# A change to a kernel

A Trainium2 kernel in raw Bass. Each change is traced through the code before it is run; then its result is given, and at the end why.

## The inputs

From the reference program:

~~~python
kernel_name = 'mk_macaron_d2_jaxref_r8_be6ae6'
~~~

The reference program's inputs, by name, type and shape:

~~~text
L0_attn_x: float32 [16, 512, 128]
L0_attn_WQ: float32 [128, 128]
L0_attn_WK: float32 [128, 128]
L0_attn_WV: float32 [128, 128]
L0_ffn_Wg: float32 [128, 8]
L0_ffn_bg: float32 [8]
L0_ffn_W1: float32 [8, 128, 512]
L0_ffn_b1: float32 [8, 512]
L0_ffn_W2: float32 [8, 512, 128]
L0_ffn_b2: float32 [8, 128]
L1_attn_W_in: float32 [512, 128]
L1_attn_conv_w1: float32 [256, 4]
L1_attn_conv_b1: float32 [256]
L1_attn_conv_w2: float32 [256, 4]
L1_attn_conv_b2: float32 [256]
L1_attn_conv_gates: float32 [2]
L1_attn_W_x: float32 [96, 256]
L1_attn_W_dt: float32 [256, 64]
L1_attn_b_dt: float32 [256]
L1_attn_A_log: float32 [256, 16]
L1_attn_D_param: float32 [256]
L1_attn_W_out: float32 [128, 256]
L1_ffn_gate_w: float32 [128, 8]
L1_ffn_w1: float32 [8, 128, 512]
L1_ffn_b1: float32 [8, 512]
L1_ffn_w2: float32 [8, 512, 128]
L1_ffn_b2: float32 [8, 128]
L1_ffn_gamma: float32 [128]
L1_ffn_beta: float32 [128]
~~~

## The kernel

This version passes the check below. Parts that the changes do not touch are left out, as marked.

~~~python
import concourse.bass as bass
from concourse import mybir
from contextlib import ExitStack
F32 = mybir.dt.float32
BF16 = mybir.dt.bfloat16
I32 = mybir.dt.int32
U32 = mybir.dt.uint32
ALU = mybir.AluOpType
ACT = mybir.ActivationFunctionType
AX = mybir.AxisListType
P = 128
BATCH, SEQ, D = 16, 512, 128
TOKENS = BATCH * SEQ
TILES = TOKENS // P
SEQ_TILES = SEQ // P
EXPERTS, TOPK, HIDDEN = 8, 2, 512
FT = HIDDEN // P
BLOCK = 256
BANK = 512
# ... lines 20 to 24 left out
ROW = D + 1 + TOPK
NOWHERE = TOPK * TOKENS
SPREAD = BLOCK // P
# ... lines 28 to 37 left out
INNER, STATES, RANK, TAPS = 256, 16, 64, 4
DT = INNER // P
PAD = 2 * (TAPS - 1)
class Chain:
    def __init__(self, eng, sem):
        self.eng, self.sem, self.n, self.base = eng, sem, 0, None
    def turn(self, i, per, turns):
        self.base, self.start, self.per, self.turns = i * per, self.n, per, turns
    def leave(self):
        assert self.n - self.start == self.per, (self.n - self.start, self.per)
        self.n = self.start + self.per * self.turns
        self.base = None
    def link(self, ins):
# ... lines 51 to 54 left out
        self.eng.wait_ge(self.sem, at if self.base is None else self.base + at)
    def __call__(self, ins):
        straight(self.link(ins))
def straight(*parts):
    for part in parts:
        for _ in part:
            pass
def then(*parts):
    for part in parts:
        yield from part
def weave(*parts):
    parts = list(parts)
    while parts:
# ... lines 68 to 73 stand in the diff
    def __init__(self, nc, name):
        self.nc, self.name, self.ctx, self.sems = nc, name, ExitStack(), []
    def sem(self, n):
        self.sems.append(self.nc.alloc_semaphore(f"{self.name}_{n}"))
        return self.sems[-1]
    def sb(self, n, shape, dtype=F32):
        return self.ctx.enter_context(self.nc.sbuf_tensor(f"{self.name}_{n}", shape, dtype))
# ... lines 81 to 94 left out
def sequences(eng, body, chain=None, links=0, steps=BATCH, tail=1):
    turns = (steps - 3 - tail) // 2
# ... lines 97 to 107 left out
class Norm:
    def __init__(self, st, k, name, double=False, tiles=SEQ_TILES, cut=None):
        self.k, self.w, self.cut = k, 2 if double else 1, cut or (lambda s: (s * tiles, tiles))
        self.asked, self.logged, self.rooted, self.begun = (st.sem(f"{name}_{n}") for n in ("asked", "logged", "rooted", "begun"))
        self.stats = st.sb(f"{name}_stats", [P, tiles, 6])
        self.scaled = st.sem(f"{name}_scaled")
        self.mean, self.odd, self.var, self.shift, self.back = (st.sb(f"{name}_{n}", [P, tiles]) for n in ("mean", "odd", "var", "shift", "back"))
        self.shifted, self.root, self.newton, self.rstd = (st.sb(f"{name}_{n}", [P, self.w, tiles]) for n in ("shifted", "root", "newton", "rstd"))
# ... lines 116 to 126 left out
        yield from chain.link(nc.vector.scalar_tensor_tensor(out=o, in0=o, scalar=0.25, in1=o, op0=ALU.mult, op1=ALU.mult))
        yield from chain.link(nc.vector.scalar_tensor_tensor(out=v, in0=v, scalar=1.0 / D, in1=o, op0=ALU.mult, op1=ALU.add))
        last = nc.vector.tensor_scalar(w[:, 0, :], v, EPS, None, ALU.add)
# ... lines 130 to 132 left out
    def act_root(self, nc, act, s):
        T = self.cut(s)[1]
        act.wait_ge(self.asked, s + 1)
        nc.scalar.activation(self.root[:, :, 0:T], self.shifted[:, :, 0:T], ACT.Ln).then_inc(self.logged, 1)
        act.wait_ge(self.logged, s + 1)
        nc.scalar.activation(self.root[:, :, 0:T], self.root[:, :, 0:T], ACT.Exp, scale=-0.5).then_inc(self.rooted, 1)
    def dve_finish(self, nc, dve, chain, s):
        T = self.cut(s)[1]
        root, newton, shifted, rstd = (v[:, :, 0:T] for v in (self.root, self.newton, self.shifted, self.rstd))
        dve.wait_ge(self.rooted, s + 1)
        yield from chain.link(nc.vector.scalar_tensor_tensor(out=newton, in0=root, scalar=-0.5, in1=root, op0=ALU.mult, op1=ALU.mult))
        yield from chain.link(nc.vector.tensor_tensor(newton, newton, shifted, ALU.mult))
        yield from chain.link(nc.vector.scalar_tensor_tensor(out=rstd, in0=newton, scalar=1.5, in1=root, op0=ALU.add, op1=ALU.mult))
# ... lines 146 to 148 left out
    def act_apply(self, nc, act, out, s):
        t0, T = self.cut(s)
        act.wait_ge(self.scaled, s + 1)
        for j in range(T):
            last = nc.scalar.activation(out[:, j, 0:D], rows_of(self.k.X, t0 + j), ACT.Identity, bias=self.shift[:, j:j + 1], scale=self.rstd[:, self.w - 1, j:j + 1])
        return last
class Router:
    def __init__(self, st, k, first, psT, psL, psP, sizes=None):
        self.k, self.first, self.psT, self.psL, self.psP = k, first, psT, psL, psP
        self.sizes, self.whole = sizes, sizes is not None
        T = self.tiles = max(sizes) if sizes else SEQ_TILES
        places = [P, 1, TILES] if sizes else [P, 2, T]
        self.norm = Norm(st, k, "r", double=not first, tiles=T, cut=self.cut)
        self.normed, self.flipped, self.turned, self.scored, self.centred = map(st.sem, ("r_normed", "r_flipped", "r_turned", "r_scored", "r_centred"))
        self.exped, self.chosen, self.placed, self.rowed, self.taken = map(st.sem, ("r_exped", "r_chosen", "r_placed", "r_rowed", "r_taken"))
        self.scattered = [st.sem(f"r_scattered{i}") for i in range(1 if self.whole else 2)]
        self.zeroed, self.tabled = st.sem("r_zeroed"), st.sem("r_tabled")
        self.xn = st.sb("r_xn", places + [ROW])
# ... lines 167 to 173 left out
        self.run = st.sb("r_run", [P, TOPK * EXPERTS])
# ... lines 175 to 193 left out
        last = n.dve_scales(nc, s)
# ... lines 195 to 208 left out
    def pe_1a(self, nc, pe, s, b):
        psT, xn = self.psT(b), self.rows(s, b)
        pe.wait_ge(self.normed, s + 1)
        for j in range(self.cut(s)[1]):
            last = nc.tensor.transpose(psT[:, j * P:(j + 1) * P], xn[:, j, 0:D], self.k.ident[:, :])
        last.then_inc(self.flipped, 1)
    def pe_1b(self, nc, pe, s, b):
        psL = self.psL(b)
        pe.wait_ge(self.turned, s + 1)
        for j in range(self.cut(s)[1]):
            last = nc.tensor.matmul(psL[:, j * EXPERTS:(j + 1) * EXPERTS], self.xnT[:, j * P:(j + 1) * P], self.k.gate_w[:, 0 if self.first else 1, :], start=True, stop=True)
        last.then_inc(self.scored, 1)
# ... lines 221 to 240 left out
    def act_2(self, nc, act, s):
        T = self.cut(s)[1]
        act.wait_ge(self.centred, s + 1)
        nc.scalar.activation(self.prob[:, 0:T, :], self.L[:, 0:T, :], ACT.Exp).then_inc(self.exped, 1)
# ... lines 245 to 283 left out
    def links(self):
        return (3, 2, 11 + 2, 3) if self.first else (3 + 1, 1, 11 + 2, 3)
    def pool_start(self, pool):
        self.last_row = pool.to_reg(DUMP - 1)
    def pool(self, pool, s, b):
        for i in range(self.copies(s)):
            self.pool_one(pool, s, b, i)
    def pool_one(self, pool, s, b, i):
        if i == 0:
            pool.wait_ge(self.rowed, s + 1)
            pool.sem_inc(self.taken, 1)
        pool.indirect_dma_start(out=self.k.xslots[:, :], out_offset=bass.IndirectOffsetOnAxis(ap=self.ids(s, b)[:, i:i + 1].bitcast(U32), axis=0),
                                in_=self.rows(s, b)[:, i // 2, :], in_offset=None, bounds_check=self.last_row, oob_is_err=False).then_inc(self.scattered[0 if self.whole else b], 16)
# ... lines 297 to 299 left out
        n1, start, length, nblk, end, before, ones = (st.sb(f"r_{n}", [P, E]) for n in names)
# ... lines 301 to 368 left out
    def __init__(self, st, k, source, tiles=SEQ_TILES, cut=None):
        self.k, self.source, self.cut = k, source, cut or (lambda s: (s * tiles, tiles))
        self.arrived = [st.sem(f"t_arrived{i}") for i in range(2)]
        self.taken, self.summed = st.sem("t_taken"), st.sem("t_summed")
        self.store = st.sb("t_rows", [P, 2, tiles, TOPK * D])
# ... lines 374 to 401 left out
STEPS = [SEQ_TILES, SEQ_TILES] + [2 * SEQ_TILES] * (TILES // SEQ_TILES // 2 - 1)
def route_stage(nc, k, name, source, first, x=None, here=(), blank=(), w=None):
    with Stage(nc, name) as st:
        st.sems.extend(here)
        psT, psL, psP = st.pb("psT", [P, 2 * SEQ_TILES * P]), st.pb("psL", [P, 2, BANK]), st.pb("psP", [P, BANK])
        R = Router(st, k, first, lambda b: psT[:, :], lambda b: psL[:, b % 2, :], lambda b: psP[:, :], STEPS)
        G = Take(st, k, source, max(STEPS), R.cut) if source is not None else None
        psG = st.pb("psG", [P, 2 * SEQ_TILES * D]) if G else None
        empty = st.sb("empty", [P, SPREAD * ROW])
        blanked, linked, cleared, loaded, gated, exped = map(st.sem, ("blanked", "linked", "cleared", "loaded", "gated", "exped"))
        if blank:
            nothing = st.sb("nothing", [P, BLOCK])
        if w:
            tap, gmax = st.sb("tap", [P, 2, TAPS, INNER]), st.sb("gmax", [P, 1])
        last = len(STEPS) - 1
        block = st.block()
        @block.vector
        def _(dve):
# ... lines 420 to 424 left out
            def stats(s):
                if G:
                    G.dve_sum(nc, dve, s, psG)
                else:
                    dve.wait_ge(here[s], 16)
                straight(R.norm.dve_stats(nc, chain, s))
# ... lines 431 to 441 left out
            if w:
                dve.wait_ge(loaded, 7 * 16)
                for c in range(2):
                    for t in range(TAPS):
                        nc.vector.tensor_tensor(k.Wtap[:, c, t, :], k.Win[:, 0:INNER], tap[:, c, t, :], ALU.mult)
                for dt in range(DT):
                    nc.vector.tensor_scalar(k.diag[:, dt, :], k.ident[:, :], k.col[:, dt, 3:4], None, ALU.mult)
                chain(nc.vector.tensor_reduce(gmax[:, :], k.gates[:, :], AX.X, ALU.max))
                nc.vector.tensor_scalar(k.gates[:, :], k.gates[:, :], gmax[:, :], None, ALU.subtract).then_inc(gated, 1)
# ... lines 451 to 457 stand in the diff
            act.preload_act_table_set("natural_log_exp_and_others")
            def head(s):
                R.norm.act_root(nc, act, s)
# ... lines 461 to 514 left out
        G = Take(st, k, source)
        linked, added, saved = st.sem("linked"), st.sem("added"), st.sem("saved")
# ... lines 517 to 539 left out
        loaded, zeroed, cleared = map(st.sem, ("loaded", "zeroed", "cleared"))
        empty = st.sb("empty", [P, SPREAD * ROW])
# ... lines 542 to 577 left out
        sem, sb, pb = st.sem, st.sb, st.pb
# ... lines 579 to 581 left out
        x_flipped, xT_ready, h_summed, h_ready, y_summed, y_biased, y_ready, weighed, g_ready, sent = map(
            sem, ("x_flipped", "xT_ready", "h_summed", "h_ready", "y_summed", "y_biased", "y_ready", "weighed", "g_ready", "sent"))
# ... lines 584 to 589 left out
        H = sb("H", [P, 2, FT, BLOCK])
        yr = sb("yr", [P, RING, SPREAD, D])
        psX = pb("psX", [P, BANK])
        psH = pb("psH", [P, FT, BANK])
        psY = pb("psY", [P, 2, BANK])
# ... lines 595 to 700 left out
def attention_stage(nc, k, wqkv, source):
    with Stage(nc, "att") as st:
        sem, sb, pb = st.sem, st.sb, st.pb
        w_ready, linked, normed, flipped, turned, q_summed, k_summed, v_summed, qk_ready, v_ready = map(
            sem, ("w_ready", "linked", "normed", "flipped", "turned", "q_summed", "k_summed", "v_summed", "qk_ready", "v_ready"))
        scored, topped, exped, p_flipped, p_turned, summed, added, holed, cleared = map(
            sem, ("scored", "topped", "exped", "p_flipped", "p_turned", "summed", "added", "holed", "cleared"))
        W = sb("W", [P, 3, P])
        xn = sb("xn", [P, 4, D])
# ... lines 710 to 713 left out
        top, ntop, total, inv = (sb(n, [P, SEQ_TILES]) for n in ("top", "ntop", "total", "inv"))
        empty = sb("empty", [P, SPREAD * ROW])
# ... lines 716 to 718 left out
        psR = pb("psR", [P, SEQ])
        G = Take(st, k, source)
        N = Norm(st, k, "n")
        R = Router(st, k, True, lambda b: psT[:, :], lambda b: psR[:, 0:4 * EXPERTS], lambda b: psR[:, 256:])
# ... lines 723 to 730 left out
        there = lambda s, d: not isinstance(s, int) or 0 <= s + d < BATCH
        positive = lambda count: not isinstance(count, int) or count > 0
# ... lines 733 to 735 left out
            def body(s, b, turn, first, last):
                if there(s, -2):
                    R.pool(pool, s - 2, b)
# ... lines 739 to 840 left out
            def normal(s):
                N.act_apply(nc, act, xn, s).then_inc(normed, 1)
# ... lines 843 to 911 left out
        def _(dve):
# ... lines 913 to 915 left out
            def stats(s, b, turn):
                yield from G.dve(nc, dve, chain, s, b, turn)
                yield from N.dve_stats(nc, chain, s)
            def normalize(s):
                yield from N.dve_finish(nc, dve, chain, s)
                N.dve_scales(nc, s).then_inc(N.scaled, 1)
# ... lines 922 to 931 left out
            def finish(s, i):
# ... lines 933 to 942 left out
            def body(s, b, turn, first, last):
                before, ahead, older = there(s, -1), there(s, 2), there(s, -2)
# ... lines 945 to 953 left out
            sequences(dve, body, chain, 2 * (3 * ST + 2 + 4 + 3 + 4 + sum(R.links())), tail=3)
            s, b = BATCH - 1, 1
            straight(finish(s, 2), R.dve_2a(nc, dve, chain, s - 1, 0), finish(s, 3))
            weave(R.dve_2b(nc, dve, chain, s - 1, 0), renormalize(s))
# ... lines 958 to 969 stand in the diff
        absv, soft = pre[:, 0:DT, :], pre[:, DT:, :]
        zs, xc, delta = (sb(n, [P, 2, DT, SEQ]) for n in ("zs", "xc", "delta"))
        low = sb("low", [RANK + 2 * STATES, SEQ])
        v, rest = sb("v", [P, DT, SEQ]), sb("rest", [P, DT, SEQ])
        RA, RH, RP = 4, 4, 4
        dA, H, HC = (sb(n, [P, r, DT, SEQ]) for n, r in (("dA", RA), ("H", RH), ("HC", RP)))
        ST, NB = SEQ_TILES, STATES
        SKIP = 9
        CHUNK, SLOTS = 2, 4
        CHUNKS = STATES // CHUNK
        BC = sb("BC", [P, SLOTS, 2, CHUNK, SEQ])
        empty = dA[:, 0, :, :].rearrange("p a t -> p (a t)")[:, 0:SPREAD * ROW]
        psA, psX, ux = pb("psA", [P, SEQ]), pb("psX", [P, DT, SEQ]), pb("ux", [P, DT, SEQ])
        psR, psY = pb("psR", [P, SEQ]), pb("psY", [P, DT, SEQ])
# ... lines 984 to 1013 stand in the diff
                sp.wait_ge(low_ready, s + 1)
                sp.dma_start(k.bc_rows[b], low[RANK:, :]).then_inc(rows_out, 16)
                sp.wait_ge(rows_out, s * 16 + 16)
                both = k.bc_rows[b].rearrange("(a k n) t -> a k n t", a=1, k=2)
                for c in range(CHUNKS):
                    if s > 0 or c >= SLOTS:
                        sp.wait_ge(hc_ready, s * NB + (c - SLOTS + 1) * CHUNK)
                    sp.dma_start(BC[:, c % SLOTS, :, :, :], both[:, :, c * CHUNK:(c + 1) * CHUNK, :].to_broadcast([P, 2, CHUNK, SEQ])).then_inc(bc_ready[c % SLOTS], 16)
                if s + 3 < BATCH:
                    G.load(sp, s + 3)
            for s in range(3):
                G.load(sp, s)
            for s in range(BATCH):
                spread(s, s % 2)
# ... lines 1028 to 1056 stand in the diff
            def steps(s, dt):
                if dt == 0:
                    pe.wait_ge(low_ready, s + 1)
# ... lines 1060 to 1157 stand in the diff
                    act.wait_ge(dt_summed, s * DT + dt + 1)
                    nc.scalar.activation(absv[:, dt, :], psA[:, :], ACT.Abs, bias=col[:, dt, 2:3]).then_inc(abs_ready, 1)
                    nc.scalar.activation(v[:, dt, :], psA[:, :], ACT.Relu, bias=col[:, dt, 2:3]).then_inc(v_half if dt == 0 else v_ready, 1)
                act.wait_ge(abs_ready, s * DT + DT)
                nc.scalar.activation(soft, absv, ACT.Exp, scale=-1.0).then_inc(u_ready, 1)
                act.wait_ge(u_ready, s + 1)
                nc.scalar.activation(rest[:, :, :], soft, ACT.Identity, bias=1.0).then_inc(one_ready, 1)
# ... lines 1165 to 1347 stand in the diff
    with ExitStack() as ctx:
        sb = lambda n, s, t=F32: ctx.enter_context(nc.sbuf_tensor(n, s, t))
        k.X = sb("X", [P, TILES, D])
        k.ident = sb("ident", [P, P])
        k.ident_bf = sb("ident_bf", [P, P], BF16)
        k.before = sb("before", [P, P], BF16)
        k.causal = sb("causal", [P, P], BF16)
        k.ones = sb("ones", [P, P], BF16)
        k.small = sb("small", [P, SMALL])
# ... lines 1357 to 1359 left out
        k.token, k.slot = sb("token", [P, TILES]), sb("slot", [P, SPREAD])
        k.pad_row = sb("pad_row", [P, EXPERTS], I32)
        k.middle = sb("middle", [P, NBLK])
# ... lines 1363 to 1368 stand in the diff
        k.xslots = nc.dram_tensor("xslots", [DUMP + BLOCK, ROW], F32, kind="Internal").ap()
        back = {n: nc.dram_tensor(f"{n}_back", [NOWHERE, D], F32, kind="Internal").ap() for n in "abcd"}
        here = [nc.alloc_semaphore(f"x_here{i}") for i in range(len(STEPS))]
# ... lines 1372 to 1382 left out
def kernel(**inputs):
# ... lines 1384 to 1420 left out
    for name, v in arrays.items():
        v = np.ascontiguousarray(v)
        given[f"in_{name}"] = v
        args.append(nc.dram_tensor(f"in_{name}", v.shape, mybir.dt.from_np(v.dtype), kind="ExternalInput").ap())
    args.append(nc.dram_tensor("out", (TOKENS, D), F32, kind="ExternalOutput").ap())
    macaron_kernel(nc, *args)
    return run(nc, [given], core_ids=[0]).results[0]["out"].reshape(BATCH, SEQ, D)
~~~

## The check

Each version is built for the chip and then run in the instruction-level simulator with its race detector on. The run must end, and the outputs must be finite and agree with the reference within bounds. A version can fail by a data race, a semaphore race, a deadlock, NaN or inf, wrong values, a read of memory that it has not written, or a refusal by the build. The simulator fills memory that was never written with NaN and refuses most reads of bytes that still belong to an earlier tile. The race detector takes semaphore waits and drains, with what follows from them, as order. Queue order serves between TensorE's matmuls and transposes, except in the row-tile case below; on another engine it does not order a compute instruction's write after an earlier compute instruction's read, whatever the distance. It also counts as data races, when nothing orders them, two engines on one PSUM bank and 32-partition quadrant, reads included; two matmuls from different row tiles of one tiling mode into one bank and quadrant; and two Pool instructions in which different Q7 cores both read or both write the same 16 partitions, the cores being counted from each operand's start partition. A wait on an engine's compute instruction covers its earlier compute instructions. Most reads of SBUF or PSUM bytes last written under another tensor's name are refused, padding included.

## Change 1, to the kernel above

~~~diff
--- before.py
+++ after.py
@@ -68,6 +68,19 @@
         for part in list(parts):
             if next(part, parts) is parts:
                 parts.remove(part)
+class Between:
+    def __init__(self):
+        self.parts = []
+    def begin(self, part):
+        if next(part, self) is not self:
+            self.parts.append(part)
+    def step(self):
+        for part in list(self.parts):
+            if next(part, self) is self:
+                self.parts.remove(part)
+    def finish(self):
+        while self.parts:
+            self.step()
 class Core:
     pass
 class Stage:
@@ -451,7 +464,9 @@
                 dve.wait_ge(exped, 2)
                 chain(nc.vector.tensor_reduce(gmax[:, :], k.gates[:, :], AX.X, ALU.add))
                 chain(nc.vector.reciprocal(gmax[:, :], gmax[:, :]))
-                nc.vector.tensor_scalar(k.gates[:, :], k.gates[:, :], gmax[:, :], None, ALU.mult)
+                chain(nc.vector.tensor_scalar(k.gates[:, :], k.gates[:, :], gmax[:, :], None, ALU.mult))
+                for c in range(2):
+                    nc.vector.tensor_scalar(k.mixer[:, c, :], k.ident[:, :], k.gates[:, c:c + 1], None, ALU.mult)
                 nc.vector.tensor_scalar(k.A[:, :, :], k.A[:, :, :], -1.0, None, ALU.mult)
         @block.scalar
         def _(act):
@@ -958,12 +973,10 @@
             weave(R.dve_2c(nc, dve, chain, s - 1, 0), R.dve_0(nc, dve, chain, s, b, s // 2))
             straight(R.dve_2a(nc, dve, chain, s, b), R.dve_2b(nc, dve, chain, s, b), R.dve_2c(nc, dve, chain, s, b))
             R.dve_tables(nc, dve, chain, st)
-CONV_STEPS = {1: 0, 2: 1, 3: 2, 4: 3, 5: 4, 6: 5}
-EMPTY_STEPS = {n + 1: g for n, g in CONV_STEPS.items()}
 def scan_stage(nc, k, source):
     with Stage(nc, "ssm") as st:
         sem, sb, pb = st.sem, st.sb, st.pb
-        Win, Wtap, Wx, Wdt, Wout, col, gates, A, diag = k.Win, k.Wtap, k.Wx, k.Wdt, k.Wout, k.col, k.gates, k.A, k.diag
+        Win, Wtap, Wx, Wdt, Wout, col, A, diag, mixer = k.Win, k.Wtap, k.Wx, k.Wdt, k.Wout, k.col, k.A, k.diag, k.mixer
         xn = sb("xn", [P, 4, D])
         hT = sb("hT", [P, PAD + SEQ])
         pre = sb("pre", [P, 2 * DT, SEQ])
@@ -984,30 +997,19 @@
         bc_ready, rows_out = [sem(f"bc_ready{i}") for i in range(SLOTS)], sem("rows_out")
         G, N = Take(st, k, source), Norm(st, k, "n")
         R = Router(st, k, False, lambda b: psR[:, :], lambda b: psR[:, 0:4 * EXPERTS], lambda b: psR[:, 256:])
-        (linked, setup, normed, flipped, turned, fronted, emptied, silu_done, halved, mixed, projected, low_ready, one_ready, dt_summed, v_ready,
-         abs_ready, u_ready, l_ready, delta_ready, ux_ready) = map(sem, "linked setup normed flipped turned fronted emptied silu_done halved mixed projected low_ready one_ready dt_summed v_ready abs_ready u_ready l_ready delta_ready ux_ready".split())
-        dA_ready, dBx_done, h_ready, hc_ready, y_summed, y_ready, out_summed, added, cleared, z_done, h_half, dBx_half, v_half = map(
-            sem, "dA_ready dBx_done h_ready hc_ready y_summed y_ready out_summed added cleared z_done h_half dBx_half v_half".split())
+        linked, setup, normed, flipped, turned, fronted, emptied, z_fronted, z_done, silu_done, mixes, mixed = map(
+            sem, "linked setup normed flipped turned fronted emptied z_fronted z_done silu_done mixes mixed".split())
+        projected, low_ready, one_ready, dt_summed, v_half, v_ready, abs_ready, u_ready, l_ready, rest_ready, sized, delta_ready, ux_ready = map(
+            sem, "projected low_ready one_ready dt_summed v_half v_ready abs_ready u_ready l_ready rest_ready sized delta_ready ux_ready".split())
+        dA_ready, dBx_half, dBx_done, h_half, h_ready, hc_ready, y_summed, y_ready, out_summed, added, cleared = map(
+            sem, "dA_ready dBx_half dBx_done h_half h_ready hc_ready y_summed y_ready out_summed added cleared".split())
         block = st.block()
-        positive = lambda count: not isinstance(count, int) or count > 0
-        there = lambda s, d: not isinstance(s, int) or 0 <= s + d < BATCH
-        def run(eng, main, between, chain=None, links=0):
-            turns = (BATCH - 6) // 2
-            def body(s, b, turn):
-                for n in range(NB):
-                    main(s, b, n)
-                    between(s, b, turn, n)
-            for s in range(3):
-                body(s, s % 2, s // 2)
-            with eng.Fori(0, turns) as i:
-                if chain is not None:
-                    chain.turn(i, links, turns)
-                body(i * 2 + 3, 1, i + 1)
-                body(i * 2 + 4, 0, i + 2)
-                if chain is not None:
-                    chain.leave()
-            for s in range(BATCH - 3, BATCH):
-                body(s, s % 2, s // 2)
+        LAST = BATCH - 1
+        there = lambda s: 0 <= s < BATCH
+        fronts = [psX[:, 0, :], psX[:, 1, :], ux[:, 0, :], ux[:, 1, :]], [psY[:, 0, :], psY[:, 1, :]]
+        def at_least(eng, signal, count):
+            if count > 0:
+                eng.wait_ge(signal, count)
         @block.sync
         def _(sp):
             def spread(s, b):
@@ -1028,29 +1030,42 @@
             R.sp_pads(nc, sp, empty, cleared)
         @block.tensor
         def _(pe):
+            def gather(s):
+                at_least(pe, delta_ready, (s - 1) * DT)
+                if s == 1:
+                    pe.wait_ge(G.taken, 1)
+                G.pe(nc, pe, s, s % 2, s // 2, psR)
             def flip(s):
                 pe.wait_ge(normed, s + 1)
-                if positive(s):
-                    pe.wait_ge(v_ready, s)
+                at_least(pe, v_ready, s)
                 for j in range(ST):
                     last = nc.tensor.transpose(psA[:, j * P:(j + 1) * P], xn[:, j, :], k.ident[:, :])
                 last.then_inc(flipped, 1)
-            def conv(s, g):
-                c, dt = g // 2, g % 2
-                if g == 0:
-                    pe.wait_ge(turned, s + 1)
-                else:
-                    pe.wait_ge(emptied, s * 6 + g)
-                if g < 2 * DT:
-                    for t in range(TAPS):
-                        back = (TAPS - 1 - t) * (c + 1)
-                        last = nc.tensor.matmul(psA[:, :], Wtap[:, c, t, dt * P:(dt + 1) * P], hT[:, PAD - back:PAD - back + SEQ], start=(t == 0), stop=(t == TAPS - 1))
-                else:
-                    last = nc.tensor.matmul(psA[:, :], Win[:, INNER + dt * P:INNER + (dt + 1) * P], hT[:, PAD:PAD + SEQ], start=True, stop=True)
+            def conv(s, g, out):
+                c, dt = g // DT, g % DT
+                pe.wait_ge(turned, s + 1)
+                if s > 0:
+                    at_least(pe, delta_ready if g == 0 else emptied, s * DT if g == 0 else s * 4 + g)
+                for t in range(TAPS):
+                    back = (TAPS - 1 - t) * (c + 1)
+                    last = nc.tensor.matmul(out, Wtap[:, c, t, dt * P:(dt + 1) * P], hT[:, PAD - back:PAD - back + SEQ], start=(t == 0), stop=(t == TAPS - 1))
                 last.then_inc(fronted, 1)
+            def conv_z(s, dt, out):
+                if s > 0:
+                    pe.wait_ge(emptied if dt == 0 else z_done, s * 4 + 4 if dt == 0 else s * DT + 1)
+                nc.tensor.matmul(out, Win[:, INNER + dt * P:INNER + (dt + 1) * P], hT[:, PAD:PAD + SEQ], start=True, stop=True).then_inc(z_fronted, 1)
+            def mix(s):
+                pe.wait_ge(silu_done, s + 1)
+                pe.wait_ge(z_done, s * DT + DT)
+                for dt, out in enumerate((psA, psR)):
+                    if dt == 1:
+                        pe.wait_ge(G.taken, min(s + 2, BATCH))
+                        at_least(pe, added, s)
+                        at_least(pe, R.rowed, s - 1)
+                    nc.tensor.matmul(out[:, :], mixer[:, 0, :], pre[:, dt, :], start=True, stop=False)
+                    nc.tensor.matmul(out[:, :], mixer[:, 1, :], pre[:, DT + dt, :], start=False, stop=True).then_inc(mixes, 1)
             def project(s, b):
-                pe.wait_ge(emptied, s * 6 + 6)
-                pe.wait_ge(mixed, s + 1)
+                pe.wait_ge(mixed, s * DT + DT)
                 for dt in range(DT):
                     last = nc.tensor.matmul(psA[0:RANK + 2 * STATES, :], Wx[:, dt, :], xc[:, b, dt, :], start=(dt == 0), stop=(dt == DT - 1))
                 last.then_inc(projected, 1)
@@ -1060,98 +1075,126 @@
                 else:
                     pe.wait_ge(v_half, s + 1)
                 nc.tensor.matmul(psA[:, :], Wdt[:, dt * P:(dt + 1) * P], low[0:RANK, :], start=True, stop=True).then_inc(dt_summed, 1)
+            def sizes(s):
+                pe.wait_ge(turned, min(s + 2, BATCH))
+                pe.wait_ge(v_ready, s + 1)
+                for dt, out in enumerate((psA, psR)):
+                    if dt == 1:
+                        at_least(pe, R.centred, s)
+                    nc.tensor.matmul(out[:, :], k.ident[:, :], v[:, dt, :], start=True, stop=False)
+                    if dt == 0:
+                        pe.wait_ge(rest_ready, s + 1)
+                    nc.tensor.matmul(out[:, :], k.ident[:, :], rest[:, dt, :], start=False, stop=False)
+                    if dt == 0:
+                        pe.wait_ge(l_ready, s + 1)
+                    nc.tensor.matmul(out[:, :], k.ident[:, :], absv[:, dt, :], start=False, stop=True).then_inc(sized, 1)
             def out(s):
                 pe.wait_ge(y_ready, s + 1)
-                if there(s, 3):
-                    pe.wait_ge(G.taken, s + 4)
+                pe.wait_ge(G.taken, min(s + 4, BATCH))
                 for j in range(ST):
                     for dt in range(DT):
                         last = nc.tensor.matmul(psR[:, j * P:(j + 1) * P], v[:, dt, j * P:(j + 1) * P], Wout[:, dt, :], start=(dt == 0), stop=(dt == DT - 1))
                 last.then_inc(out_summed, 1)
             def total(s, b, n):
                 pe.wait_ge(hc_ready, s * NB + n + 1)
-                if n == 0 and positive(s):
-                    pe.wait_ge(y_ready, s)
+                if n == 0:
+                    at_least(pe, y_ready, s)
                 if n == SKIP:
                     for dt in range(DT):
                         nc.tensor.matmul(psY[:, dt, :], diag[:, dt, :], xc[:, b, dt, :], start=False, stop=False)
                 for dt in range(DT):
                     last = nc.tensor.matmul(psY[:, dt, :], k.ident[:, :], HC[:, n % RP, dt, :], start=(n == 0), stop=(n == NB - 1))
                 last.then_inc(y_summed, 1)
-            def main(s, b, n):
-                if n == 0 and there(s, -1):
-                    total(s - 1, 1 - b, NB - 2)
-                    total(s - 1, 1 - b, NB - 1)
-                if n >= 2:
-                    total(s, b, n - 2)
-            def between(s, b, turn, n):
-                if there(s, -1):
-                    if n == 2:
-                        out(s - 1)
-                    if n == 7:
-                        pe.wait_ge(added, s)
-                        R.pe_1a(nc, pe, s - 1, 1 - b)
-                    if n == 9:
-                        R.pe_1b(nc, pe, s - 1, 1 - b)
-                    if n == 13:
-                        R.pe_2(nc, pe, s - 1, 1 - b)
-                if there(s, 1):
-                    if n in CONV_STEPS:
-                        conv(s + 1, CONV_STEPS[n])
-                    if n == 10:
-                        project(s + 1, 1 - b)
-                    if n == 11:
-                        steps(s + 1, 0)
-                    if n == 12:
-                        steps(s + 1, 1)
-                if there(s, 2):
-                    if n == 0:
-                        if there(s, -2):
-                            pe.wait_ge(R.rowed, s - 1)
-                        G.pe(nc, pe, s + 2, b, turn + 1, psR)
-                    if n == 15:
-                        flip(s + 2)
+            def logits(s):
+                pe.wait_ge(added, s + 1)
+                at_least(pe, mixed, min(s + 2, BATCH) * DT)
+                at_least(pe, R.rowed, s)
+                R.pe_1a(nc, pe, s, s % 2)
+            def places(s):
+                at_least(pe, added, min(s + 2, BATCH))
+                R.pe_2(nc, pe, s, s % 2)
             pe.wait_ge(setup, 1)
-            G.pe(nc, pe, 0, 0, 0, psR)
+            gather(0)
             flip(0)
-            for g in range(6):
-                conv(0, g)
+            gather(1)
+            for g in range(4):
+                conv(0, g, fronts[0][g])
+            for dt in range(DT):
+                conv_z(0, dt, fronts[1][dt])
+            mix(0)
             project(0, 0)
             steps(0, 0)
             steps(0, 1)
-            G.pe(nc, pe, 1, 1, 0, psR)
             flip(1)
-            run(pe, main, between)
-            for n in range(NB - 2, NB):
-                total(BATCH - 1, 1, n)
-            out(BATCH - 1)
-            R.pe_1a(nc, pe, BATCH - 1, 1)
-            R.pe_1b(nc, pe, BATCH - 1, 1)
-            R.pe_2(nc, pe, BATCH - 1, 1)
+            sizes(0)
+            for s in range(BATCH):
+                b = s % 2
+                before, after, later, older = there(s - 1), there(s + 1), there(s + 2), there(s - 2)
+                for n in range(NB):
+                    if n == 0 and before:
+                        total(s - 1, 1 - b, NB - 2)
+                        total(s - 1, 1 - b, NB - 1)
+                    if n >= 2:
+                        total(s, b, n - 2)
+                    if n == 0 and later:
+                        gather(s + 2)
+                    if n == 2 and before:
+                        out(s - 1)
+                    if 1 <= n <= 4 and after:
+                        conv(s + 1, n - 1, psA[:, :])
+                    if n == 5 and older:
+                        places(s - 2)
+                    if n in (5, 6) and after:
+                        conv_z(s + 1, n - 5, psA[:, :])
+                    if n == 8 and after:
+                        mix(s + 1)
+                    if n == 9 and after:
+                        project(s + 1, 1 - b)
+                    if n == 10 and before:
+                        logits(s - 1)
+                    if n == 10 and after:
+                        steps(s + 1, 0)
+                    if n == 11 and after:
+                        steps(s + 1, 1)
+                    if n == 12 and before:
+                        R.pe_1b(nc, pe, s - 1, 1 - b)
+                    if n == 12 and later:
+                        flip(s + 2)
+                    if n == 14 and after:
+                        sizes(s + 1)
+            total(LAST, 1, NB - 2)
+            total(LAST, 1, NB - 1)
+            places(LAST - 1)
+            pe.wait_ge(R.rowed, LAST)
+            out(LAST)
+            logits(LAST)
+            R.pe_1b(nc, pe, LAST, 1)
+            R.pe_2(nc, pe, LAST, 1)
         @block.scalar
         def _(act):
             def to_hT(s):
                 act.wait_ge(flipped, s + 1)
                 nc.scalar.activation(hT[:, PAD:], psA[:, :], ACT.Copy).then_inc(turned, 1)
-            def empty(s, b, g):
-                c, dt = g // 2, g % 2
-                act.wait_ge(fronted, s * 6 + g + 1)
-                if g < 4:
-                    nc.scalar.activation(pre[:, g, :], psA[:, :], ACT.Identity, bias=col[:, dt, c:c + 1]).then_inc(emptied, 1)
-                else:
-                    nc.scalar.activation(zs[:, b, dt, :], psA[:, :], ACT.Copy).then_inc(emptied, 1)
-            def silu(s, b):
+            def empty(s, g, front):
+                act.wait_ge(fronted, s * 4 + g + 1)
+                nc.scalar.activation(pre[:, g, :], front, ACT.Identity, bias=col[:, g % DT, g // DT:g // DT + 1]).then_inc(emptied, 1)
+            def silu(s, b, front):
                 act.preload_act_table_set("silu_and_others")
-                act.wait_ge(emptied, s * 6 + 6)
+                act.wait_ge(z_fronted, s * DT + 1)
+                at_least(act, y_ready, s - 1)
+                nc.scalar.activation(zs[:, b, 0, :], front[0], ACT.Silu).then_inc(z_done, 1)
+                act.wait_ge(emptied, s * 4 + 4)
                 nc.scalar.activation(pre[:, :, :], pre[:, :, :], ACT.Silu).then_inc(silu_done, 1)
-                nc.scalar.activation(zs[:, b, :, :], zs[:, b, :, :], ACT.Silu).then_inc(z_done, 1)
+                act.wait_ge(z_fronted, s * DT + 2)
+                nc.scalar.activation(zs[:, b, 1, :], front[1], ACT.Silu).then_inc(z_done, 1)
                 act.preload_act_table_set("natural_log_exp_and_others")
-                act.wait_ge(silu_done, s + 1)
-                nc.scalar.activation(xc[:, b, :, :], pre[:, 0:DT, :], ACT.Identity, scale=gates[:, 0:1]).then_inc(halved, 1)
+            def to_xc(s, b):
+                for dt, front in enumerate((psA, psR)):
+                    act.wait_ge(mixes, s * DT + dt + 1)
+                    nc.scalar.activation(xc[:, b, dt, :], front[:, :], ACT.Copy).then_inc(mixed, 1)
             def to_low(s):
                 act.wait_ge(projected, s + 1)
-                if positive(s):
-                    act.wait_ge(rows_out, s * 16)
+                at_least(act, rows_out, s * 16)
                 nc.scalar.activation(low[:, :], psA[0:RANK + 2 * STATES, :], ACT.Copy).then_inc(low_ready, 1)
             def soften(s):
                 for dt in range(DT):
@@ -1165,183 +1208,180 @@
                 act.preload_act_table_set("natural_log")
                 nc.scalar.activation(absv, soft, ACT.Ln, bias=1.0).then_inc(l_ready, 1)
                 act.preload_act_table_set("natural_log_exp_and_others")
+            def to_delta(s, b):
+                for dt, front in enumerate((psA, psR)):
+                    act.wait_ge(sized, s * DT + dt + 1)
+                    nc.scalar.activation(delta[:, b, dt, :], front[:, :], ACT.Copy).then_inc(delta_ready, 1)
             def decay(s, b, n):
                 if n == 0:
-                    act.wait_ge(delta_ready, s + 1)
-                if positive(s * NB + n - RA + 1):
-                    act.wait_ge(h_ready, s * NB + n - RA + 1)
+                    act.wait_ge(delta_ready, s * DT + DT)
+                at_least(act, h_ready, s * NB + n - RA + 1)
                 for dt in range(DT):
                     last = nc.scalar.activation(dA[:, n % RA, dt, 1:], delta[:, b, dt, 1:], ACT.Exp, scale=A[:, dt, n:n + 1])
                 last.then_inc(dA_ready, 1)
-            def main(s, b, n):
-                if n + 2 < NB:
-                    decay(s, b, n + 2)
-                elif there(s, 1):
-                    decay(s + 1, 1 - b, n + 2 - NB)
-            def between(s, b, turn, n):
-                if there(s, -1):
-                    if n == 4:
-                        R.norm.act_root(nc, act, s - 1)
-                    if n == 6:
-                        R.act_0(nc, act, s - 1, 1 - b, turn - 1 + b)
-                    if n == 8:
-                        R.act_1(nc, act, s - 1, 1 - b)
-                    if n == 10:
-                        R.act_2(nc, act, s - 1)
-                if there(s, 1):
-                    if n in EMPTY_STEPS:
-                        empty(s + 1, 1 - b, EMPTY_STEPS[n])
-                    if n == 0:
-                        to_hT(s + 1)
-                    if n == 7 and there(s, 2):
-                        N.act_root(nc, act, s + 2)
-                    if n == 8:
-                        silu(s + 1, 1 - b)
-                    if n == 11:
-                        to_low(s + 1)
-                    if n == 12:
-                        soften(s + 1)
-                if there(s, 2):
-                    if n == 11:
-                        N.act_apply(nc, act, xn, s + 2).then_inc(normed, 1)
+            def normal(s):
+                N.act_apply(nc, act, xn, s).then_inc(normed, 1)
             act.preload_act_table_set("natural_log_exp_and_others")
             act.wait_ge(setup, 1)
             N.act_root(nc, act, 0)
-            N.act_apply(nc, act, xn, 0).then_inc(normed, 1)
+            normal(0)
             to_hT(0)
-            for g in range(6):
-                empty(0, 0, g)
-            silu(0, 0)
+            for g in range(4):
+                empty(0, g, fronts[0][g])
+            silu(0, 0, fronts[1])
+            to_xc(0, 0)
             to_low(0)
+            N.act_root(nc, act, 1)
+            normal(1)
             soften(0)
-            N.act_root(nc, act, 1)
-            N.act_apply(nc, act, xn, 1).then_inc(normed, 1)
+            to_hT(1)
+            to_delta(0, 0)
             decay(0, 0, 0)
             decay(0, 0, 1)
-            run(act, main, between)
-            R.norm.act_root(nc, act, BATCH - 1)
-            R.act_0(nc, act, BATCH - 1, 1, (BATCH - 1) // 2)
-            R.act_1(nc, act, BATCH - 1, 1)
-            R.act_2(nc, act, BATCH - 1)
+            for s in range(BATCH):
+                b = s % 2
+                before, after, later = there(s - 1), there(s + 1), there(s + 2)
+                for n in range(NB):
+                    if n + 2 < NB:
+                        decay(s, b, n + 2)
+                    elif after:
+                        if n + 2 == NB:
+                            to_delta(s + 1, 1 - b)
+                        decay(s + 1, 1 - b, n + 2 - NB)
+                    if 2 <= n <= 5 and after:
+                        empty(s + 1, n - 2, psA[:, :])
+                    if n == 5 and later:
+                        N.act_root(nc, act, s + 2)
+                    if n == 6 and before:
+                        R.norm.act_root(nc, act, s - 1)
+                    if n == 6 and after:
+                        silu(s + 1, 1 - b, (psA[:, :], psA[:, :]))
+                    if n == 8 and after:
+                        to_xc(s + 1, 1 - b)
+                    if n == 9 and after:
+                        to_low(s + 1)
+                    if n == 9 and before:
+                        R.act_0(nc, act, s - 1, 1 - b, (s - 1) // 2)
+                    if n == 10 and before:
+                        R.act_1(nc, act, s - 1, 1 - b)
+                    if n == 10 and later:
+                        normal(s + 2)
+                    if n == 11 and after:
+                        soften(s + 1)
+                    if n == 13 and before:
+                        R.act_2(nc, act, s - 1)
+                    if n == 13 and later:
+                        to_hT(s + 2)
+            R.norm.act_root(nc, act, LAST)
+            R.act_0(nc, act, LAST, 1, LAST // 2)
+            R.act_1(nc, act, LAST, 1)
+            R.act_2(nc, act, LAST)
         @block.gpsimd
         def _(pool):
-            def main(s, b, n):
-                pool.wait_ge(h_ready, s * NB + n + 1)
-                if n + 1 < NB or there(s, 1):
-                    pool.wait_ge(dBx_half, s * NB + n + 2)
-                if positive(s * NB + n - RP + 1):
-                    pool.wait_ge(y_summed, s * NB + n - RP + 1)
-                nc.gpsimd.tensor_tensor(HC[:, n % RP, :, :], H[:, n % RH, :, :], BC[:, n // CHUNK % SLOTS, 1, n % CHUNK:n % CHUNK + 1, :].to_broadcast([P, DT, SEQ]), ALU.mult).then_inc(hc_ready, 1)
-            def between(s, b, turn, n):
-                if n < 8 and there(s, -2):
-                    R.pool_one(pool, s - 2, b, n)
             R.pool_start(pool)
-            run(pool, main, between)
-            R.pool(pool, BATCH - 2, 0)
-            R.pool(pool, BATCH - 1, 1)
+            for s in range(BATCH):
+                for n in range(NB):
+                    pool.wait_ge(h_ready, s * NB + n + 1)
+                    if s < LAST or n + 1 < NB:
+                        pool.wait_ge(dBx_done, s * NB + n + 2)
+                    at_least(pool, y_summed, s * NB + n - RP + 1)
+                    nc.gpsimd.tensor_tensor(HC[:, n % RP, :, :], H[:, n % RH, :, :], BC[:, n // CHUNK % SLOTS, 1, n % CHUNK:n % CHUNK + 1, :].to_broadcast([P, DT, SEQ]), ALU.mult).then_inc(hc_ready, 1)
+                    if n >= 8 and there(s - 2):
+                        R.pool_one(pool, s - 2, s % 2, n - 8)
+            R.pool(pool, LAST - 1, 0)
+            R.pool(pool, LAST, 1)
         @block.vector
         def _(dve):
             chain = Chain(dve, linked)
-            def stats(s, b, turn):
+            small = Between()
+            def take(s):
                 G.dve_sum(nc, dve, s, psR)
-                straight(N.dve_stats(nc, chain, s))
             def normalize(s):
-                straight(N.dve_finish(nc, dve, chain, s))
+                yield from N.dve_finish(nc, dve, chain, s)
                 N.dve_scales(nc, s).then_inc(N.scaled, 1)
-            def mix(s, b):
-                dve.wait_ge(halved, s + 1)
-                nc.vector.scalar_tensor_tensor(out=xc[:, b, :, :], in0=pre[:, 2:4, :], scalar=gates[:, 1:2], in1=xc[:, b, :, :],
-                                               op0=ALU.mult, op1=ALU.add).then_inc(mixed, 1)
-            def step_sizes_1(s, b):
+            def correct(s):
                 dve.wait_ge(one_ready, s + 1)
-                chain(nc.vector.scalar_tensor_tensor(out=rest[:, :, :], in0=rest[:, :, :], scalar=-1.0, in1=soft, op0=ALU.add, op1=ALU.subtract))
-            def step_sizes_2(s, b):
-                dve.wait_ge(l_ready, s + 1)
-                chain(nc.vector.tensor_tensor(rest[:, :, :], absv, rest[:, :, :], ALU.subtract))
-                nc.vector.tensor_tensor(delta[:, b, :, :], rest[:, :, :], v[:, :, :], ALU.add).then_inc(delta_ready, 1)
-                dve.wait_ge(delta_ready, s + 1)
-                if positive(s):
-                    dve.wait_ge(dBx_done, s * NB)
+                nc.vector.scalar_tensor_tensor(out=rest[:, :, :], in0=rest[:, :, :], scalar=-1.0, in1=soft, op0=ALU.add, op1=ALU.subtract, reverse1=True).then_inc(rest_ready, 1)
+            def weigh(s, b):
+                dve.wait_ge(delta_ready, s * DT + DT)
+                at_least(dve, dBx_done, s * NB)
                 nc.vector.tensor_tensor(ux[:, :, :], delta[:, b, :, :], xc[:, b, :, :], ALU.mult).then_inc(ux_ready, 1)
             def gated(s, b):
                 dve.wait_ge(y_summed, s * NB + NB)
-                dve.wait_ge(z_done, s + 1)
+                dve.wait_ge(z_done, s * DT + DT)
                 nc.vector.tensor_tensor(v[:, :, :], psY[:, :, :], zs[:, b, :, :], ALU.mult).then_inc(y_ready, 1)
             def add(s):
                 dve.wait_ge(out_summed, s + 1)
                 four = k.X[:, bass.ds(s * ST, ST), :]
                 nc.vector.tensor_tensor(four, four, psR[:, :].rearrange("p (a d) -> p a d", a=ST), ALU.add).then_inc(added, 1)
-            def main(s, b, n):
+                dve.wait_ge(added, s + 1)
+            def state(s, n):
+                m = s * NB + n
                 if n == 0:
                     dve.wait_ge(ux_ready, s + 1)
                 c = n // CHUNK
                 if n % CHUNK == 0:
                     dve.wait_ge(bc_ready[c % SLOTS], (s * (CHUNKS // SLOTS) + c // SLOTS + 1) * 16)
-                if positive(s * NB + n):
-                    dve.wait_ge(h_half, s * NB + n)
+                at_least(dve, h_half, m)
                 nc.vector.tensor_tensor(psX[:, 0, :], ux[:, 0, :], BC[:, c % SLOTS, 0, n % CHUNK, :], ALU.mult).then_inc(dBx_half, 1)
-                if positive(s * NB + n):
-                    dve.wait_ge(h_ready, s * NB + n)
+                small.step()
+                at_least(dve, h_ready, m)
                 nc.vector.tensor_tensor(psX[:, 1, :], ux[:, 1, :], BC[:, c % SLOTS, 0, n % CHUNK, :], ALU.mult).then_inc(dBx_done, 1)
-                dve.wait_ge(dBx_half, s * NB + n + 1)
-                dve.wait_ge(dA_ready, s * NB + n + 1)
-                if positive(s * NB + n - RH + 1):
-                    dve.wait_ge(hc_ready, s * NB + n - RH + 1)
+                small.step()
+                dve.wait_ge(dBx_half, m + 1)
+                dve.wait_ge(dA_ready, m + 1)
+                at_least(dve, hc_ready, m - RH + 1)
                 nc.vector.tensor_tensor_scan(H[:, n % RH, 0, :], dA[:, n % RA, 0, :], psX[:, 0, :], 0.0, ALU.mult, ALU.add).then_inc(h_half, 1)
-                dve.wait_ge(dBx_done, s * NB + n + 1)
+                dve.wait_ge(dBx_done, m + 1)
                 nc.vector.tensor_tensor_scan(H[:, n % RH, 1, :], dA[:, n % RA, 1, :], psX[:, 1, :], 0.0, ALU.mult, ALU.add).then_inc(h_ready, 1)
-            def between(s, b, turn, n):
-                if there(s, -1):
-                    if n == 1:
-                        gated(s - 1, 1 - b)
-                    if n == 3:
-                        add(s - 1)
-                        dve.wait_ge(added, s)
-                        straight(R.norm.dve_stats(nc, chain, s - 1))
-                    if n == 5:
-                        straight(R.dve_0(nc, dve, chain, s - 1, 1 - b, turn - 1 + b))
-                    if n == 10:
-                        straight(R.dve_2a(nc, dve, chain, s - 1, 1 - b))
-                    if n == 12:
-                        straight(R.dve_2b(nc, dve, chain, s - 1, 1 - b))
-                    if n == 14:
-                        straight(R.dve_2c(nc, dve, chain, s - 1, 1 - b))
-                if there(s, 1):
-                    if n == 10:
-                        mix(s + 1, 1 - b)
-                    if n == 14:
-                        step_sizes_1(s + 1, 1 - b)
-                    if n == 15:
-                        step_sizes_2(s + 1, 1 - b)
-                if there(s, 2):
-                    if n == 2:
-                        stats(s + 2, b, turn + 1)
-                    if n == 9:
-                        normalize(s + 2)
             nc.vector.memset(hT[:, 0:PAD], 0.0)
             for r in range(RA):
                 nc.vector.memset(dA[:, r, :, 0:1], 0.0)
             R.dve_start(nc).then_inc(setup, 1)
             dve.wait_ge(setup, 1)
-            stats(0, 0, 0)
-            normalize(0)
-            mix(0, 0)
-            step_sizes_1(0, 0)
-            step_sizes_2(0, 0)
-            stats(1, 1, 0)
-            normalize(1)
-            links = 4 + 3 + 4 + sum(R.links()) + 2
-            run(dve, main, between, chain, 2 * links)
-            s, b = BATCH - 1, 1
-            gated(s, b)
-            add(s)
-            dve.wait_ge(added, BATCH)
+            take(0)
+            straight(N.dve_stats(nc, chain, 0), normalize(0))
+            take(1)
+            straight(N.dve_stats(nc, chain, 1), normalize(1))
+            correct(0)
+            weigh(0, 0)
+            for s in range(BATCH):
+                b = s % 2
+                before, after, later, older = there(s - 1), there(s + 1), there(s + 2), there(s - 2)
+                for n in range(NB):
+                    state(s, n)
+                    if n == 1 and before:
+                        gated(s - 1, 1 - b)
+                    if n == 2 and later:
+                        take(s + 2)
+                        small.begin(N.dve_stats(nc, chain, s + 2))
+                    if n == 3 and before:
+                        add(s - 1)
+                        small.begin(R.norm.dve_stats(nc, chain, s - 1))
+                    if n == 5 and later:
+                        small.begin(normalize(s + 2))
+                    if n == 5 and older:
+                        small.begin(R.dve_2c(nc, dve, chain, s - 2, b))
+                    if n == 6 and before:
+                        small.begin(R.dve_0(nc, dve, chain, s - 1, 1 - b, (s - 1) // 2))
+                    if n == 12 and before:
+                        small.begin(R.dve_2a(nc, dve, chain, s - 1, 1 - b))
+                    if n == 13 and after:
+                        correct(s + 1)
+                    if n == 13 and before:
+                        small.begin(R.dve_2b(nc, dve, chain, s - 1, 1 - b))
+                    if n == 15 and after:
+                        weigh(s + 1, 1 - b)
+            small.finish()
+            gated(LAST, 1)
+            straight(R.dve_2c(nc, dve, chain, LAST - 1, 0))
+            add(LAST)
             clear_rows(nc, empty).then_inc(cleared, 1)
-            straight(R.norm.dve_stats(nc, chain, s))
-            straight(R.dve_0(nc, dve, chain, s, b, s // 2))
-            straight(R.dve_2a(nc, dve, chain, s, b))
-            straight(R.dve_2b(nc, dve, chain, s, b))
-            straight(R.dve_2c(nc, dve, chain, s, b))
+            straight(R.norm.dve_stats(nc, chain, LAST))
+            straight(R.dve_0(nc, dve, chain, LAST, 1, LAST // 2))
+            straight(R.dve_2a(nc, dve, chain, LAST, 1))
+            straight(R.dve_2b(nc, dve, chain, LAST, 1))
+            straight(R.dve_2c(nc, dve, chain, LAST, 1))
             R.dve_tables(nc, dve, chain, st)
 def macaron_kernel(nc, x, consts, l0_pack, l1_pack, l0_b2, l1_b2, wqkv, l0_bg, l0_wg, l1_wg, gamma, beta, w_in, taps, w_x, w_dt, w_out, col, conv_gates, out):
     k = Core()
@@ -1363,6 +1403,7 @@
         k.block_row = sb("block_row", [P, NBLK], I32)
         k.owner = sb("owner", [P, NBLK], I32)
         k.Win, k.Wtap, k.diag = sb("Win", [P, 2 * INNER]), sb("Wtap", [P, 2, TAPS, INNER]), sb("diag", [P, DT, P])
+        k.mixer = sb("mixer", [P, 2, P])
         k.Wx, k.Wdt, k.Wout = sb("Wx", [P, DT, RANK + 2 * STATES]), sb("Wdt", [RANK, INNER]), sb("Wout", [P, DT, D])
         k.col, k.gates, k.A = sb("col", [P, DT, 4 + STATES]), sb("gates", [P, 2]), sb("A", [P, DT, STATES])
         k.bc_rows = nc.dram_tensor("bc_rows", [2, 2 * STATES, SEQ], F32, kind="Internal").ap()
~~~

### Trace

1. Hunks in diff order.
- `Between`: a list of generators, each advanced one yield per `step()`.
- Route stage: the gate product becomes chained, and two `tensor_scalar` writes fill `k.mixer`.
- Scan setup: `CONV_STEPS`, `run` and `positive` go; the semaphores are renamed and extended; `fronts` names the `psX`, `ux` and `psY` banks; `at_least` waits only when the count exceeds 0.
- PE: `gather`, `conv`, `conv_z`, `mix` (psA, psR), `sizes` (psA, psR), `logits`, `places`, and an unrolled schedule.
- ACT: `empty`, `silu`, `to_xc`, `to_delta`, unrolled.
- Pool: unrolled; the scatters move to n ≥ 8.
- DVE: `correct`, `weigh`, `small`, unrolled.
- `k.mixer`: `[P, 2, P]`, 1 KiB per partition.

2. Mixer and gates. Does the mixer read finished gates? `chain(nc.vector.tensor_scalar(k.gates...ALU.mult))` now waits for the product, and the two mixer writes follow. Both inputs are SBUF with a `[P,1]` scalar, which is legal on VectorE. The scan stage reads `mixer` under the name that wrote it. Closed.

3. Arithmetic. The old delta was ln(w) − ((w−1) − u) + v. The new `correct` with `reverse1=True`, read as swapping the second operation's operands, gives u − (w−1), and `sizes` sums v + rest + absv through the identity. The value is the same. Whether the builder takes that keyword is not shown in the printed lines.

4. Prologue on PSUM. `conv(0, g)` goes to four separate banks (psX and ux) and `conv_z(0, dt)` to psY. ACT reads them in `empty` and `silu`. DVE first writes ux in `weigh(0, 0)` after `dve.wait_ge(delta_ready, 2)`; that is an ACT instruction after all those reads, so it covers them. `mix(0)` waits silu_done 1, z_done 2 and `G.taken` min(2, 16) = 2; `at_least(pe, added, 0)` and `at_least(pe, R.rowed, -1)` emit nothing. DVE gives taken 2 in `take(1)`, before `normalize(1)`, so no cycle exists there.

5. Prologue, continued. `project(0, 0)` waits mixed 2. `steps(0, 0)` waits low_ready 1, and `steps(0, 1)` waits v_half 1. ACT meanwhile does `to_low(0)`, `N.act_root(1)`, `normal(1)` and `soften(0)`; DVE `normalize(1)` needs only rooted 2. `flip(1)` waits normed 2 and v_ready 1. `sizes(0)` waits turned 2, v_ready 1, rest_ready 1 and l_ready 1; its `at_least(pe, R.centred, 0)` emits nothing. `to_delta(0, 0)` brings delta_ready to 2. The prologue completes.

6. Trip s = 0, psA. `conv(1, 0)` waits turned 2 and delta_ready 2, so both the transpose copy and `to_delta` are past. `conv(1, 1..3)` wait emptied 5, 6, 7. `conv_z(1, 0)` waits emptied 8; `conv_z(1, 1)` waits z_done 3, which ACT gives after reading psA for dt = 0. `pre` is rewritten by `empty(1, g)` only after fronted 5 and later, which follows delta_ready 2 and hence `correct(0)` and `sizes(0)`. No unordered pair on psA.

7. Trip s = 0, n = 8: `if n == 8 and after: mix(s + 1)` calls `mix(1)`. Its first half waits silu_done 2 and z_done 4; ACT's n = 6 `silu(1, ...)` gives both. For dt = 1 it waits `G.taken` min(3, 16) = 3; `gather(2)` at n = 0 and `take(2)` at DVE n = 2 give it. Then `at_least(pe, added, s)` with the parameter 1 emits a wait for added ≥ 1. Who gives added 1?

8. The printed `added` increment is in `add(s)`, one per call: `...ALU.add).then_inc(added, 1)`. The first call is `if n == 3 and before: add(s - 1)`; `before` is `there(-1)`, false at s = 0. So `add(0)` stands at DVE s = 1, n = 3, and waits `out_summed` 1. `out(0)` on PE stands at s = 1, n = 2, behind `mix(1)` in PE's own stream. PE therefore waits for an increment that needs a later PE instruction.

9. Can DVE arrive independently? Before s = 1 it meets `correct(1)` at s = 0, n = 13, waiting one_ready 2. ACT gives that in `soften(1)` at n = 11, behind `to_xc(1, 1)` at n = 8, whose second half waits mixes ≥ 1 * 2 + 1 + 1 = 4. The fourth `mixes` increment belongs to the matmul blocked in step 7. ACT stops there, and DVE stops at n = 13 at the latest. In trip 0 Pool only waits on `h_ready`, `dBx_done` and `y_summed`. No engine can release PE.

10. Is the count perhaps offset somewhere? The removed code waited `pe.wait_ge(added, s)` before `R.pe_1a(nc, pe, s - 1, 1 - b)`, so added = s means `add(s - 1)` is done, one increment per sequence from zero. At trip s the latest available is `add(s - 1)`, count s, while `mix(s + 1)` asks for s + 1. A middle trip, s = 7, asks for 8 with 7 available. The mismatch is constant.

11. The neighbouring waits show the same shift. `at_least(pe, R.rowed, s - 1)` in `mix(s + 1)` asks rowed s; `pool_one` waits `rowed, s + 1` for sequence s, so that means `dve_2c(s - 1)`, begun at trip s + 1, n = 5. From s = 1 it would also block. `at_least(pe, R.centred, s)` in `sizes(s + 1)` asks centred s + 1, hence `dve_2a(s)`, begun at trip s + 1, n = 12; `sizes(1)` would already block at trip 0.

12. Remaining places, briefly. `logits(s - 1)` asks mixed only (s + 1) * 2, but `project(s + 1, ...)` at PE n = 9 has already waited (s + 2) * 2, which covers psR's read by `to_xc`. In `small`, `dve_2a` ends within `state(s, 13)` if the printed link count 1 holds, before `dve_2b` begins. Pool's scatters for s − 2 sit at n ≥ 8, after `dve_2c(s - 2)` at n = 5. Scans read one SBUF and one PSUM tensor, as VectorE's limit of one PSUM tensor input (the Trainium skill, "PSUM — Partial Sum Buffer") requires. The 1 KiB growth is small, and the space total cannot be formed from the printed lines.

13. Weighing. The wait `added ≥ 1` in `mix(1)` is certain on every schedule and is met in the first main trip, after a prologue that traces clean. PE waits on DVE's `add(0)`, which needs PE's later `out(0)`, with ACT and DVE stopped behind `mixes`. The only earlier risk is the builder's handling of `reverse1`. The forecast is a deadlock in the scan stage.

Verdict before the run: it deadlocks (chance of passing: 3 in 100).

### Result

The version deadlocked.

~~~text
DeadlockException: Deadlock detected!
simulate(): machine quiescent with 43 timeline(s) still parked — deadlock:
  core 0 I-10219: parked on SemWait { wait: SyncWait { sync_type: semaphore, id: 146, ant_name: Some("ssm_low_ready"), wait_mode: sem_ge_imm, wait_value: Some(2), wait_reg: None }, receive_overhead_ns: 0 }
  core 0 I-10772: parked on SemWait { wait: SyncWait { sync_type: semaphore, id: 167, ant_name: Some("ssm_added"), wait_mode: sem_ge_imm, wait_value: Some(1), wait_reg: None }, receive_overhead_ns: 29 }
  core 0 I-13246: parked on SemWait { wait: SyncWait { sync_type: semaphore, id: 143, ant_name: Some("ssm_mixes"), wait_mode: sem_ge_imm, wait_value: Some(4), wait_reg: None }, receive_overhead_ns: 8 }
[cut]
~~~

## Trying a fix

Steps 7 to 11 found it: `ssm_added` 1 is PE's wait in `mix(1)`, `ssm_mixes` 4 ACT's, `ssm_low_ready` 2 SP's; the rest is cut. All three shifted counts need one less. `places(LAST - 1)` likewise asks `added` 16 before `out(LAST)`: cap it at `LAST`.

~~~diff
--- before.py
+++ after.py
@@ -1061,6 +1061,6 @@
                     if dt == 1:
                         pe.wait_ge(G.taken, min(s + 2, BATCH))
-                        at_least(pe, added, s)
-                        at_least(pe, R.rowed, s - 1)
+                        at_least(pe, added, s - 1)
+                        at_least(pe, R.rowed, s - 2)
                     nc.tensor.matmul(out[:, :], mixer[:, 0, :], pre[:, dt, :], start=True, stop=False)
                     nc.tensor.matmul(out[:, :], mixer[:, 1, :], pre[:, DT + dt, :], start=False, stop=True).then_inc(mixes, 1)
@@ -1081,5 +1081,5 @@
                 for dt, out in enumerate((psA, psR)):
                     if dt == 1:
-                        at_least(pe, R.centred, s)
+                        at_least(pe, R.centred, s - 1)
                     nc.tensor.matmul(out[:, :], k.ident[:, :], v[:, dt, :], start=True, stop=False)
                     if dt == 0:
@@ -1112,5 +1112,5 @@
                 R.pe_1a(nc, pe, s, s % 2)
             def places(s):
-                at_least(pe, added, min(s + 2, BATCH))
+                at_least(pe, added, min(s + 2, LAST))
                 R.pe_2(nc, pe, s, s % 2)
             pe.wait_ge(setup, 1)
~~~

At trip s the waits now ask for `add(s - 1)`, `dve_2c(s - 2)` and `dve_2a(s - 1)`, all begun earlier in that trip, and these are the last readers of `psR` before each rewrite. After the loop `places(LAST - 1)` asks for 15, which is available. No space or semaphore is added. The remaining risk lies in left-out Router lines, whose interleaving was never run past trip 0, and in `reverse1`; a pass is likely. Chance of passing: 80 in 100.

The patched version passed the check.

The run bears out the three lowered counts and the cap at `LAST` together; no run tested one of these hunks alone, and the patched version was not run on a chip. The patch cures the fault: PE still waits for the earlier readers of `psR`, and no part of the change or overlap is given up. That `dve_2c` gives `rowed` and `dve_2a` gives `centred` rests on left-out Router lines. The printed code shows no further place to mend.

## Why change 1 failed

The rule comes from the code: a wait must not need an increment that depends on a later instruction of the same stream. Before the change no matmul for the next sequence's mix used `psR`, and `pe.wait_ge(added, s)` stood at n = 7, behind `out(s - 1)` at n = 2.

A chip would hang as well: the Trainium skill, "Debugging Trainium Hangs", lists unsatisfiable semaphore waits as a cause.

The trace in hindsight. The forecast was right. Steps 7 and 8 decided it, and step 9 named the ACT wait that the message prints. Step 9's bound holds, since DVE already stops at `state(0, 11)`, where dA_ready 12 is missing. Step 11's two further shifts are real and the patched version corrects both; their link to `dve_2a` and `dve_2c` rests partly on left-out lines. The trace missed `places(LAST - 1)`, where `min(s + 2, BATCH)` gave 16. Step 3's doubt about `reverse1` is settled: the kernel built, and the patched version keeps it and passes.

To carry over. When a schedule calls a helper for another sequence than the current trip's, put the argument of that call into each of its waits and find the increment's place. Check that it does not need a later instruction of the waiting engine, and repeat this for the calls after the last trip.
